# A change to a kernel

A Trainium2 kernel in raw Bass. Each change is traced through the code before it is run; then its result is given, and at the end why.

## The inputs

From the reference program:

~~~python
kernel_name = 'mk_gnn_preln_d4_gnn_r32_960b0e'
~~~

The reference program's inputs, by name, type and shape:

~~~text
x: float32 [3125, 64]
src: int32 [50000]
dst: int32 [50000]
edge_attr_32: float32 [50000, 32]
edge_type_16: int32 [50000]
edge_type_8: int32 [50000]
L0_gnn_weight: float32 [16, 64, 64]
L1_gnn_W_l: float32 [64, 64]
L1_gnn_b_l: float32 [64]
L1_gnn_W_r: float32 [64, 64]
L2_gnn_w1: float32 [160, 64]
L2_gnn_b1: float32 [64]
L2_gnn_w2: float32 [64, 64]
L2_gnn_b2: float32 [64]
L2_gnn_w3: float32 [128, 64]
L2_gnn_b3: float32 [64]
L2_gnn_w4: float32 [64, 64]
L2_gnn_b4: float32 [64]
L2_gnn_gamma: float32 [64]
L2_gnn_beta: float32 [64]
L3_gnn_rule_ids: int32 [4]
L3_gnn_W_r: float32 [8, 64, 64]
L3_gnn_Wq_w: float32 [64, 64]
L3_gnn_Wq_bias: float32 [64]
L3_gnn_Wk_w: float32 [192, 64]
L3_gnn_Wk_bias: float32 [64]
L3_gnn_rule_emb: float32 [32, 64]
L3_gnn_bias: float32 [64]
L3_gnn_ln_g: float32 [64]
L3_gnn_ln_b: float32 [64]
~~~

## The kernel

This version passes the check below. Parts that the changes do not touch are left out, as marked.

~~~python
import concourse.bass as bass
from concourse import mybir
from contextlib import ExitStack
P = 128
SG = 8
def network(nc, a, out, N, E):
    fp32, i32, bf16 = mybir.dt.float32, mybir.dt.int32, mybir.dt.bfloat16
    ALU, ACT = mybir.AluOpType, mybir.ActivationFunctionType
    AX = mybir.AxisListType.X
    PE_ = mybir.EngineType.PE
    SP_ = mybir.EngineType.SP
    DVE_, ACT_ = mybir.EngineType.DVE, mybir.EngineType.Activation
    D = a["x"].shape[1]
    ED = a["edge_attr_32"].shape[1]
    R0 = a["L0_gnn_weight"].shape[0]
    R3 = a["L3_gnn_W_r"].shape[0]
    NR = a["L3_gnn_rule_ids"].shape[0]
    TE = -(-E // P)
    TN = -(-N // P)
    SLOTS = -(-(TE + TN - 1) // (2 * SG)) * 2 * SG
    G = SLOTS // SG
    SC = -(-SLOTS // P)
    NT = TN + 1
    assert NT % 2 == 0 and SLOTS - (TE + TN - 1) <= 1 and G % 2 == 0
    M = NT // 2
    C = NT * D
    ELAST = E - (TE - 1) * P
    NLAST = N - (TN - 1) * P
    EPS = 1e-5
    ctx = ExitStack()
    with ctx:
        def sb(name, shape, dt=fp32):
            return ctx.enter_context(nc.sbuf_tensor(name, shape, dt))
        def sem(name):
            return ctx.enter_context(nc.semaphore(name))
        def dram(name, shape, dt=fp32):
            return nc.dram_tensor(name, shape, dt, kind="Internal").ap()
# ... lines 38 to 46 left out
        src_d = dram("tile_source", (SC * P, P))
        W = D + 1
        PIECES = (16, 16, 12, 8)
        FIRST = [sum(PIECES[:c]) for c in range(len(PIECES))]
        START = [SG * f for f in FIRST]
        ROWS_OF = [SG * n for n in PIECES]
        flat = sb("flat", [P, SLOTS * D])
        values = flat[:, 0:2 * P * W].rearrange("p (s d) -> p s d", d=W)
        taken = [0]
        def early(rows_, shape, dt=fp32):
            n = 1
            for k in shape:
                n *= k
            x = flat[0:rows_, taken[0]:taken[0] + n]
            taken[0] += n
            assert taken[0] <= SLOTS * (D - 3)
            if dt != fp32:
                x = x.bitcast(dt)
            if len(shape) == 1:
                return x
            names = "abcd"[:len(shape)]
            return x.rearrange(f"p ({' '.join(names)}) -> p {' '.join(names)}", **dict(zip(names, shape)))
        PLACES = 64
        got = early(P, [PLACES * W])
        ident = sb("ident", [P, P])
# ... lines 72 to 75 left out
        iota_node = sb("iota_node", [P, NT])
# ... lines 77 to 93 left out
        ROWS = ["L1_gnn_b_l", "L2_gnn_b1", "L2_gnn_b3", "L2_gnn_b4", "L2_gnn_gamma", "L2_gnn_beta",
# ... lines 95 to 102 left out
        def row(name, t0=0, t1=NT):
            return rows[:, ROWS.index(name), :].unsqueeze(1).broadcast_to([P, t1 - t0, D])
# ... lines 105 to 133 left out
        uT = early(P, [M, P])
# ... lines 135 to 138 left out
        RING = 4
        TG = -(-TE // SG)
        TRING = PLACES // SG
        got0 = got.rearrange("p (t d) -> p t d", d=W)
# ... lines 143 to 149 left out
        ea = ea_room.rearrange("p (b k) -> p b k", b=2)
        src_oh_at = taken[0]
        eaT = early(P, [2, 2, P])
        msg = sb("msg", [P, 2, SG, D])
        stage = early(P, [4, R0 * D])
        ea_rows = stage.rearrange("p b k -> p (b k)")
        assert P * ED == 4 * R0 * D
        base = sb("base", [P, SC * P])
        rule_e = sb("rule_e", [P, P, NR])
        pack = early(P, [SC, 4, P], i32)
        dprev = early(P, [SC, P], i32)
        dnext = early(P, [SC, P], i32)
        work = [early(P, [SC, P]) for _ in range(3)]
        drel_rows = early(P, [SC, P // 2]).bitcast(bf16)
        ps = ctx.enter_context(nc.psum_tensor("ps", [P, 4096], fp32))
        acc = ps[:, 0:2048]
        aux = ps[:, 2048:4096]
        tp = [ps[:, 2048:2560], ps[:, 2560:3072]]
# ... lines 168 to 177 left out
        PICK, CH, ON_DVE = 4, 5, 3
        BINS, BIN = 7, CH * PICK * P // 2
        assert TN % CH == 0 and src_oh_at + BINS * BIN <= taken[0] and (2 * PICK + PICK) * P <= M * P
        src_oh = flat[:, src_oh_at:src_oh_at + BINS * BIN].bitcast(bf16).rearrange("p (q t k) -> p q t k", q=BINS, t=CH)
        src_far = uT.rearrange("p m k -> p (m k)")[:, 2 * PICK * P:3 * PICK * P].bitcast(bf16).rearrange("p (a k) -> p a k", a=CH - ON_DVE)
        src_row = uT.rearrange("p m k -> p (m k)")[:, 0:2 * PICK * P].rearrange("p (b k) -> p b k", b=2)
        top, fore, back = [sb(name, [P, P]) for name in ("top", "fore", "back")]
        carry_f = sb("carry_f", [1, P + 1])
        carry_b = sb("carry_b", [1, P + 1])
        carry_col = sb("carry_col", [P, 2])
        drop = sb("drop", [1, 1])
        drop_b = sb("drop_b", [P, 1])
        rescale = sb("rescale", [P, NT])
# ... lines 191 to 195 left out
        PAIRS = ("wk1", "w1a", "w1b", "w3a", "wq", "wl", "wr", "w23", "w4", "centre")
# ... lines 197 to 204 left out
        HALVES = ((0, 16), (16, NT))
        assert 8 < M <= 16 and M * P + 2 * NR * M <= 2048
        def pair(name):
            return paired[:, PAIRS.index(name), :]
        def part(x, t0, t1):
            return x[:, t0:t1, :]
        PITCH, SHIFT = 73, 3
        assert all((SHIFT + PITCH * n) // 512 == (SHIFT + PITCH * n + W - 1) // 512 for n in range(NT)) and SHIFT + PITCH * NT <= 2048
        mixed = acc[:, SHIFT:SHIFT + PITCH * NT].rearrange("p (t d) -> p t d", d=PITCH)
        QR = D + NR
        AT3 = 1536 + 4 * SC
        WIDE, ASIDE = 127, 56
        LAST = SC - 1
        KEPT = (PIECES[LAST - 1] * SG) * W
# ... lines 219 to 221 left out
        def room_of(n):
            return SHIFT + PITCH * n - ASIDE * (n % 7 == 6)
        assert ASIDE <= WIDE - W and all(room_of(n) // 512 == (room_of(n) + WIDE - 1) // 512 for n in range(NT))
        qr_ps = [ps[:, 2048 + 1024 * k:2048 + 1024 * (k + 1)].rearrange("p (q s c) -> p q s c", q=2, s=4) for k in range(2)]
        assert QR <= P
        picked_ps = [aux[:, 1024 * q:1024 * q + 256 * PICK].rearrange("p (k c) -> p k c", k=PICK)[:, :, 0:3 * D].rearrange("p k (a d) -> p k a d", a=3)
                     for q in range(2)]
        room = [ps[:, 2048 + 512 * k:2048 + 512 * (k + 1)] for k in range(4)]
        def tiles(x):
            return x[:, 0:C].rearrange("p (t d) -> p t d", t=NT)
        S = {}
        def s(name):
            if name not in S:
                S[name] = sem(name)
            return S[name]
        for name in ("init", "const", "scratch", "x_in", "weights", "dst_in", "dve"):
            s(name)
        tile_gat = [s(f"tiles_gathered{b}") for b in range(TRING)]
        drows = [s("drow_in0"), s("drow_in1")]
        srcs = [s("src_in0"), s("src_in1")]
        eas = [s("ea_in0"), s("ea_in1")]
        tab = [s(f"table_out{b}") for b in range(4)]
        INIT, INIT_W = 6, 4
        assert G % RING == 0
        def loaded(engine, row_, largest):
            _, values_ = nc.values_load_multi_w_load_instructions(
                row_, engines=[engine], min_val=0, max_val=largest,
                skip_runtime_bounds_check_because="counted on the chip from the destinations")
            return values_
        def slot_tiles(engine, g):
            return loaded(engine, slot_row[0:1, g, 0, :], NT - 1)
        def slot_places(engine, g):
            return loaded(engine, slot_row[0:1, g, 1, :], (PLACES - 1) * W)
        def slot_places3(engine, g):
            return loaded(engine, slot_row[0:1, g, 2, :], (PLACES - 1) * 2 * D)
        def tiles_in(k):
            return min(SG, TE - k * SG)
        PICKS = 22
        def picks_of(k):
            return PICK if k % 2 and 1 <= k // 2 <= PICKS else 0
        def tiles_landed(eng, l, k):
            b = k % TRING
            def gathered_in(n, q):
                return tiles_in(q) - (picks_of(q) if n == 1 else 0)
            of_layers = sum(gathered_in(n, q) for n in range(l) for q in range(b, TG, TRING))
            eng.wait_ge(tile_gat[b], 16 * (of_layers + sum(gathered_in(l, q) for q in range(b, k + 1, TRING))))
        EARLY = 6
        TAKE_EA = (12, 22, 32, 42)
        def groups(eng, step):
            for g in range(G):
                step(g, g % RING, G - g)
        BIG, FAR = 1e38, 2.0 ** 20
        def chunk(eng, c, step):
            for lg in range(PIECES[c]):
                step(FIRST[c] + lg, lg, lg % RING, PIECES[c] - lg)
        def summed(c, lg, left):
            if c == 0:
                return []
            if c == 1:
                return [lg]
            if c == 2:
                once = PIECES[c] - RING
                return [FIRST[c - 1] + lg] if lg < once else [FIRST[c - 1] + once + 2 * (lg - once) + k for k in range(2)]
            return [FIRST[c - 1] + 2 * lg + k for k in range(2)] if 2 * lg < PIECES[c - 1] else []
        def half_of(c, lg, b, left, k):
            return b % 2 if c < 2 or (c == 2 and left > RING) else k
        assert PIECES == (16, 16, 12, 8) and sum(PIECES) == G and SC == 4 and RING == 4
        NW = 0
        block = ctx.enter_context(nc.Block())
        WEIGHTS = []
        def weight(dst, src):
            WEIGHTS.append((dst, src))
# ... lines 294 to 315 left out
        NW = 16 * len(WEIGHTS)
        SCR = 16 * 13
        @block.sync
        def _(sp):
# ... lines 320 to 328 left out
                sp.dma_start(tile_pack[:, j, 0:SC - 1, :], a[name][0:(SC - 1) * P * P].rearrange("(c p k) -> p c k", p=P, k=P)).then_inc(s("tiles_in"), 16)
                sp.dma_start(tile_pack[0:TE - 1 - (SC - 1) * P, j, SC - 1, :],
                             a[name][(SC - 1) * P * P:full].rearrange("(p k) -> p k", k=P)).then_inc(s("tiles_in"), 16)
                sp.dma_start(tile_pack[TE - 1 - (SC - 1) * P:TE - (SC - 1) * P, j, SC - 1, 0:ELAST], a[name][full:E].unsqueeze(0)).then_inc(s("tiles_in"), 16)
# ... lines 333 to 341 left out
            def table_out(l, n, b, table):
                sp.wait_ge(s("tabA"), NT * l + n + 1)
                sp.wait_ge(s("tabB"), NT * l + n + 1)
                sp.dma_start(table[bass.ds(n * P, P), :], stage[:, b, :]).then_inc(tab[b], 16)
            def tables_out(l, table):
                for n in range(NT):
                    table_out(l, n, n % 4, table)
# ... lines 349 to 352 left out
            sp.dma_start(ea_d[0:E, :].rearrange("(p k) d -> p (k d)", p=16), a["edge_attr_32"].rearrange("(p k) d -> p (k d)", p=16)).then_inc(s("ea_scratch"), 16)
            sp.dma_start(ea_d[E:TE * P, :].rearrange("n d -> (n d)").unsqueeze(0), zeros[0:1, :].unsqueeze(1).broadcast_to([1, (TE * P - E) * ED // 512, 512])).then_inc(s("ea_scratch"), 16)
            sp.wait_ge(s("work"), 1)
            for c in range(SC):
                sp.dma_start(drel_d[START[c]:START[c] + ROWS_OF[c], :], drel_rows[0:ROWS_OF[c], c, :]).then_inc(s("drel_out"), 16)
            sp.wait_ge(s("tile_work"), 1)
            sp.dma_start(src_d.rearrange("(c p) k -> p c k", p=P), src_rows).then_inc(s("src_out"), 16)
            sp.wait_ge(s("src_out"), 16)
            sp.wait_ge(s("drel_out"), 16 * SC)
# ... lines 362 to 364 left out
            def plain_table(src_, table, signal, count):
                for k, (t0, t1) in enumerate(HALVES):
                    sp.wait_ge(s(signal), count + k)
                    sp.dma_start(table[t0 * P:t1 * P, :].rearrange("(t p) d -> p t d", p=P), part(src_, t0, t1)).then_inc(s("plain_table_out"), 16)
            def src_in(q, b):
                first = (q + 1) * 2 * SG + 2 * SG - PICK
                sp.dma_start(src_row[:, b], src_d[first:first + PICK, :].rearrange("t k -> (t k)").unsqueeze(0).broadcast_to([P, PICK * P])).then_inc(srcs[b], 16)
            sp.wait_ge(s("tables_made"), 1)
            for q in range(2):
                src_in(q, q)
            plain_table(h[:], table1_d, "h", 3)
            for q in range(2, PICKS):
                sp.wait_ge(s("src_used"), BINS + TN // CH * (q - 1))
                src_in(q, q % 2)
            plain_table(u, table2_d, "plain_table", 1)
            def ea_in(g, b):
                sp.wait_ge(s("eaT_ps"), g + 1)
                sp.dma_start(ea[:, b, :].rearrange("e (s d) -> e s d", s=SG), ea_slot_d[g * SG:(g + 1) * SG, :].rearrange("s (e d) -> e s d", d=ED)).then_inc(eas[b], 16)
            def drow_in(k, g, b):
                sp.wait_ge(s("ohT"), k * G + g + 1)
                sp.dma_start(drow[:, b], drel_d[bass.ds(g * SG, SG), :].rearrange("t k -> (t k)").unsqueeze(0).broadcast_to([P, SG * P])
                             .rearrange("p (s k) -> p s k", s=SG)).then_inc(drows[b], 16)
            sp.wait_ge(s("ea_slot_out"), 16 * SC)
            for g in range(G):
                drow_in(0, g, g % 2)
                ea_in(g, g % 2)
            tables_out(1, table3_d)
            for g in range(G):
                drow_in(1, g, g % 2)
            sp.wait_ge(s("x_done"), 1)
            sp.dma_start(out[0:HALVES[0][1] * P, :].rearrange("(t p) d -> p t d", p=P), part(xs, *HALVES[0])).then_inc(s("stored"), 16)
            sp.wait_ge(s("x_done"), 2)
            sp.dma_start(out[HALVES[1][0] * P:(TN - 1) * P, :].rearrange("(t p) d -> p t d", p=P), xs[:, HALVES[1][0]:TN - 1, :]).then_inc(s("stored"), 16)
            sp.dma_start(out[(TN - 1) * P:N, :], xs[0:NLAST, TN - 1, :]).then_inc(s("stored"), 16)
            sp.wait_ge(s("stored"), 48)
        @block.gpsimd
        def _(pool):
            nc.gpsimd.iota(iota_n[:], pattern=[[1, P]], base=0, channel_multiplier=0, allow_small_or_imprecise_dtypes=True).then_inc(s("const"), 1)
            nc.gpsimd.iota(iota_tile[:], pattern=[[P, SC]], base=0, channel_multiplier=1, allow_small_or_imprecise_dtypes=True).then_inc(s("const"), 1)
            for c in range(SC):
                nc.gpsimd.iota(iota_slot[:, c:c + 1], pattern=[[1, 1]], base=START[c], channel_multiplier=1, allow_small_or_imprecise_dtypes=True).then_inc(s("const"), 1)
            nc.gpsimd.iota(iota_p[:], pattern=[[1, 1]], base=0, channel_multiplier=1, allow_small_or_imprecise_dtypes=True).then_inc(s("const"), 1)
            nc.gpsimd.iota(iota_node[:], pattern=[[P, NT]], base=0, channel_multiplier=1, allow_small_or_imprecise_dtypes=True).then_inc(s("const"), 1)
            nc.gpsimd.memset(ident[:], 0.0).then_inc(s("ident0"), 1)
            pool.wait_ge(s("ident0"), 1)
            nc.gpsimd.affine_select(out=ident[:], in_=ident[:], compare_op=ALU.not_equal, fill=1.0, base=0,
                                    pattern=[[-1, P]], channel_multiplier=1).then_inc(s("const"), 1)
            pool.wait_ge(s("init"), INIT)
            dflat = dst_d.rearrange("t k -> (t k)")
            pool.dma_start(dflat[0:1].unsqueeze(0), fill_i[0:1, 0:1]).then_inc(s("scratch_fill"), 16)
            pool.dma_start(dflat[E + 1:(TE + 1) * P].unsqueeze(0), fill_i[0:1, 0:(TE + 1) * P - E - 1]).then_inc(s("scratch_fill"), 16)
            pool.wait_ge(s("scratch_fill"), 32)
            pool.wait_ge(s("scratch"), SCR)
# ... lines 418 to 423 left out
                nc.gpsimd.indirect_dma_start(dprev[0:n, c, :], None, dst_d[:, :], at_).then_inc(s("packed"), 16)
                nc.gpsimd.indirect_dma_start(dnext[0:n, c, :], None, dst_d[:, :], at_, element_offset=2).then_inc(s("packed"), 16)
            pool.wait_ge(s("tables_made"), 1)
            for b in range(4):
                pool.wait_ge(tab[b], 16 * len(range(b, NT, 4)))
            def gather_tiles(l, k, table, dest, idx):
                for t in range(k * SG, k * SG + tiles_in(k) - (picks_of(k) if l == 1 else 0)):
                    at_ = bass.IndirectOffsetOnAxis(ap=idx[:, t:t + 1], axis=0)
                    nc.gpsimd.indirect_dma_start(dest(t % PLACES), None, table, at_).then_inc(tile_gat[k % TRING], 16)
            for g in range(TG):
                if g >= TRING:
                    pool.wait_ge(s("used"), g - TRING + 3 + 3)
                gather_tiles(0, g, table0_d.rearrange("n (r d) -> (n r) d", d=D), lambda p: got0[:, p, 0:D], tile_idx0)
                if g in TAKE_EA:
# ... lines 438 to 447 left out
            for g in range(TG):
                if g >= TRING:
                    pool.wait_ge(s("used"), G + g - TRING + 3 + 3)
                gather_tiles(1, g, table1_d[:, :], lambda p: got0[:, p, 0:D], tile_idx1)
            pool.wait_ge(s("plain_table_out"), 64)
            for g in range(TG):
                if g >= TRING:
                    pool.wait_ge(s("edge_sum"), g - TRING + 3 + 2)
                gather_tiles(2, g, table2_d[:, :], lambda p: got0[:, p, 0:D], tile_idx1)
            for b in range(4):
                pool.wait_ge(tab[b], 32 * len(range(b, NT, 4)))
            got3 = flat[:, RING3:RING3 + PLACES * 2 * D].rearrange("p (t d) -> p t d", d=2 * D)
            for k in range(TG):
# ... lines 461 to 463 left out
                if k >= TRING:
                    pool.wait_ge(s("scored"), k - TRING + 3 + 3)
                    pool.wait_ge(s("values"), k - TRING + 3 + 1)
                gather_tiles(3, k, table3_d.rearrange("n (r d) -> (n r) d", d=2 * D), lambda p: got3[:, p, :], tile_idx3)
        @block.vector
        def _(dve):
            V = nc.vector
            chain = [0]
            def link(ins):
                chain[0] += 1
                ins.then_inc(s("dve"), 1)
                dve.wait_ge(s("dve"), chain[0])
# ... lines 476 to 482 left out
            def stage_free(eng, l, n):
                before = l * len(range(n % 4, NT, 4)) + n // 4
                if before:
                    eng.wait_ge(tab[n % 4], 16 * before)
            def table_half(n):
                dve.wait_ge(s("tab_ps"), 2 * n + 1)
                stage_free(dve, 0, n)
                V.tensor_copy(stage[:, n % 4, 0:512], acc[:, (n % 2) * 1024:(n % 2) * 1024 + 512]).then_inc(s("tabA"), 1)
            sums, squares = [0], [0]
            def centred(x, t0, t1):
                link(V.tensor_reduce(mean[:, t0:t1], part(x, t0, t1), AX, ALU.add))
                link(V.tensor_scalar(mean[:, t0:t1], mean[:, t0:t1], 1.0 / D, None, ALU.mult))
                V.tensor_tensor(part(v, t0, t1), part(x, t0, t1), mean[:, t0:t1].unsqueeze(2).broadcast_to([P, t1 - t0, D]), ALU.subtract).then_inc(s("centred"), 1)
            def deviation(between=None):
                for t0, t1 in HALVES:
                    squares[0] += 1
                    dve.wait_ge(s("squared"), squares[0])
                    link(V.tensor_reduce(var[:, t0:t1], part(u, t0, t1), AX, ALU.add))
                V.tensor_scalar(var[:], var[:], 1.0 / D, EPS, ALU.mult, ALU.add).then_inc(s("var"), 1)
                sums[0] += 1
                if between:
                    between()
                dve.wait_ge(s("std"), sums[0])
                link(V.reciprocal(std[:], std[:]))
            def each(x, t0, t1):
                return x[:, t0:t1].unsqueeze(2).broadcast_to([P, t1 - t0, D])
            def rectified():
                deviation()
                for t0, t1 in HALVES:
                    V.scalar_tensor_tensor(part(h, t0, t1), part(v, t0, t1), 0.0, each(std, t0, t1), ALU.max, ALU.mult).then_inc(s("h"), 1)
# ... lines 513 to 537 left out
            dve.wait_ge(s("tiles_in"), 16 * 9)
# ... lines 539 to 599 left out
            def onehots(g, b):
                for j in range(SG):
                    last = V.tensor_scalar(oh[:, b, j, :], iota_n[:], drel[:, bass.ds(g * SG + j, 1)], None, ALU.is_equal)
                last.then_inc(s("oh"), 1)
            def onehots_T(k, g, b):
                dve.wait_ge(drows[b], (k * G // 2 + 1) * 16 + (g - b) * 8)
                V.tensor_scalar(ohT[:, b], drow[:, b], iota_p[:, 0:1], None, ALU.is_equal).then_inc(s("ohT"), 1)
            def first_layer():
                for g in range(G):
                    dve.wait_ge(s("used"), g + 1)
                    onehots(g, g % 2)
            def sources(q, b):
                dve.wait_ge(srcs[b], 8 * (q - b) + 16)
                for c in range(TN // CH):
                    m = TN // CH * q + c
                    dve.wait_ge(s("src_used"), m + 1)
                    for k in range(ON_DVE):
                        one = V.tensor_scalar(src_oh[:, m % BINS, k, :], src_row[:, b], iota_node[:, CH * c + k:CH * c + k + 1], None, ALU.is_equal)
                        if k < ON_DVE - 1:
                            link(one)
                    one.then_inc(s("src_oh"), 1)
                    dve.wait_ge(s("src_oh"), TN // CH * q + c + 1)
            def picked(q, b):
                dve.wait_ge(s("src_used"), BINS + TN // CH * (q + 1))
                first = ((q + 1) * 2 * SG + 2 * SG - PICK) % PLACES
                V.tensor_reduce(got0[:, first:first + PICK, 0:D], picked_ps[b].rearrange("p k a d -> p k d a"), AX, ALU.add).then_inc(s("picked"), 1)
            def mean_layer():
                for i in range(G // 2):
                    q = i
                    if q < PICKS:
                        sources(q, q % 2)
                    dve.wait_ge(s("used"), G + 2 * i + 1)
                    onehots(2 * i, 0)
                    if q < PICKS:
                        picked(q, q % 2)
                    dve.wait_ge(s("used"), G + 2 * i + 2)
                    onehots(2 * i + 1, 1)
# ... lines 637 to 645 left out
            def blocks(name, ps_):
                for q in range(2):
                    hf = slice(q * D, (q + 1) * D)
                    link(V.tensor_copy(pair(name)[hf, hf], ps_[hf]))
            def less_mean(x):
                link(V.tensor_reduce(mean_col, x, AX, ALU.add))
                link(V.tensor_scalar(mean_col, mean_col, 1.0 / D, None, ALU.mult))
                link(V.tensor_scalar(x, x, mean_col[:, 0:1], None, ALU.subtract))
# ... lines 654 to 694 left out
            link(V.tensor_copy(h_parts[:, 1], h_rest))
            V.tensor_tensor(h_parts[:, 2], h_rest, h_parts[:, 1], ALU.subtract).then_inc(s("qn"), 1)
            for b in range(4):
                dve.wait_ge(tab[b], 16 * len(range(b, NT, 4)))
# ... lines 699 to 724 left out
                dve.wait_ge(s("node_mm"), 9 + k)
                V.tensor_tensor(part(pre2, t0, t1), part(pre2, t0, t1), part(tiles(acc), t0, t1), ALU.add).then_inc(s("update_in"), 1)
            for k, (t0, t1) in enumerate(HALVES):
                dve.wait_ge(s("node_mm"), 11 + k)
                V.tensor_tensor(part(h, t0, t1), part(tiles(aux), t0, t1), row("L2_gnn_b4", t0, t1), ALU.add).then_inc(s("update_in"), 1)
            link(V.tensor_tensor(xs[:], xs[:], row("L2_gnn_beta"), ALU.add))
            def before2(g, b):
                dve.wait_ge(s("eb_ps"), g + 1)
                onehots_T(0, g, b)
                dve.wait_ge(s("used"), 2 * G + g + 1)
                onehots(g, b)
            def step2(g, b, left):
                if left > 1:
                    before2(g + 1, (b + 1) % 2)
                dve.wait_ge(s("eb_ps"), g + 3)
                if g < TG:
                    tiles_landed(dve, 2, g)
                place = slot_places(DVE_, g)
                for j in range(SG):
                    last = V.tensor_tensor(msg[:, b % 2, j, :], eb[b % 2][:, j * D:(j + 1) * D], got[:, bass.ds(place[j], D)], ALU.add)
                last.then_inc(s("edge_sum"), 1)
            dve.sem_inc(s("edge_sum"), 1)
            before2(0, 0)
            groups(dve, step2)
            dve.wait_ge(s("used"), 2 + 3 * G)
            t0, t1 = HALVES[0]
            V.tensor_copy(part(u, t0, t1), part(tiles(acc), t0, t1)).then_inc(s("u"), 1)
            for k, (t0, t1) in enumerate(HALVES):
                dve.wait_ge(s("node_mm"), 13 + k)
# ... lines 754 to 763 left out
            for n in range(NT):
                dve.wait_ge(s("node_mm"), 17 + (n >= HALVES[1][0]))
                stage_free(dve, 1, n)
                V.tensor_tensor(stage[:, n % 4, :].rearrange("p (r q d) -> p r q d", q=2, d=D)[:, :, 1, :],
                                aux[:, n * D:(n + 1) * D].unsqueeze(1).broadcast_to([P, R3, D]), rel_key[:], ALU.add).then_inc(s("tabA"), 1)
            for k, (t0, t1) in enumerate(HALVES):
                dve.wait_ge(s("node_mm"), 19 + k)
                V.tensor_tensor(qn[:, t0:t1, 0:D], part(tiles(aux), t0, t1), row("L3_gnn_Wq_bias", t0, t1), ALU.add).then_inc(s("qn"), 1)
            V.tensor_tensor(qn[:, :, D:QR], aux[:, M * P:M * P + NT * NR].rearrange("p (t r) -> p t r", r=NR),
                            bqk.unsqueeze(1).broadcast_to([P, NT, NR]), ALU.add).then_inc(s("qn"), 1)
            def before3(g, b):
                dve.wait_ge(s("qr_ps"), g + 1)
                onehots_T(1, g, b)
# ... lines 777 to 789 left out
            def weights_of(w, b):
                dve.wait_ge(s("used"), 3 * G + w + 1)
                for j in range(SG):
                    last = V.tensor_scalar(oh[:, b % 2, j, :], iota_n[:], drel[:, bass.ds(w * SG + j, 1)], base[:, bass.ds(w * SG + j, 1)], ALU.is_equal, ALU.mult)
                last.then_inc(s("oh"), 1)
            def last_weights_of(k):
                w = FIRST[LAST] + k
                dve.wait_ge(s("used"), 3 * G + (w + 1 if k < 2 else FIRST[LAST] + 2 if k < 4 else w - 1))
                for j in range(SG):
                    last = V.tensor_scalar((oh, ohT)[k % 4 // 2][:, k % 2, j, :], iota_n[:], drel[:, bass.ds(w * SG + j, 1)], base[:, bass.ds(w * SG + j, 1)], ALU.is_equal, ALU.mult)
                last.then_inc(s("oh"), 1)
            def step3(c):
                def step(g, lg, b, left):
                    if left > 1:
                        before3(g + 1, (b + 1) % 2)
                    for k, w in enumerate(summed(c, lg, left)):
                        weights_of(w, half_of(c, lg, b, left, k))
                    score(g, lg, b)
                return step
# ... lines 809 to 868 left out
        def _(act):
            A = nc.scalar
            roots, moved, squares = [0], [0], [0]
            def root():
                for t0, t1 in HALVES:
                    squares[0] += 1
                    act.wait_ge(s("centred"), squares[0])
                    A.activation(part(u, t0, t1), part(v, t0, t1), ACT.Square).then_inc(s("squared"), 1)
                roots[0] += 1
                act.wait_ge(s("var"), roots[0])
                A.activation(std[:], var[:], ACT.Sqrt).then_inc(s("std"), 1)
            def take_transposed(dest):
                for m in range(0, M, 4):
                    n = min(4, M - m)
                    act.wait_ge(s("T_ps"), moved[0] + 1)
                    A.copy(dest[:, m:m + n, :], tp[moved[0] % 2][:, 0:n * P].rearrange("p (m k) -> p m k", m=n)).then_inc(s("T_sb"), 1)
                    moved[0] += 1
            def stage_free(l, n):
                before = l * len(range(n % 4, NT, 4)) + n // 4
                if before:
                    act.wait_ge(tab[n % 4], 16 * before)
            root()
            take_transposed(hT)
            for n in range(NT):
                stage_free(0, n)
                at_ = (n % 2) * 1024
                if n == EARLY:
                    act.wait_ge(s("tabA"), EARLY)
                if n >= EARLY:
                    act.wait_ge(s("tab_ps"), 2 * n + 1)
                    A.copy(stage[:, n % 4, 0:512], acc[:, at_:at_ + 512]).then_inc(s("tabA"), 1)
                act.wait_ge(s("tab_ps"), 2 * n + 2)
                A.copy(stage[:, n % 4, 512:1024], acc[:, at_ + 512:at_ + 1024]).then_inc(s("tabB"), 1)
            root()
            take_transposed(hT)
            act.wait_ge(s("qn"), 1)
            act.wait_ge(s("stage_over"), 1)
            for q in range(PICKS):
                act.wait_ge(srcs[q % 2], 8 * (q - q % 2) + 16)
                for c in range(TN // CH):
                    m = TN // CH * q + c
                    act.wait_ge(s("src_used"), m + 1)
                    if m:
                        act.wait_ge(s("src_oh_act"), m)
                    for k in range(ON_DVE, CH):
                        t = CH * c + k
                        last = A.activation(src_far[:, k - ON_DVE], src_row[:, q % 2], ACT.Square, bias=iota_node[:, t:t + 1], scale=-1.0)
                    last.then_inc(s("src_far"), 1)
                    act.wait_ge(s("src_far"), m + 1)
                    for k in range(ON_DVE, CH):
                        last = A.activation(src_oh[:, m % BINS, k, :], src_far[:, k - ON_DVE], ACT.Relu, bias=1.0, scale=-1.0)
                    last.then_inc(s("src_oh_act"), 1)
            take_transposed(uT)
            for k, (t0, t1) in enumerate(HALVES):
                act.wait_ge(s("elu_in"), 1 + k)
                A.activation(part(v, t0, t1), part(v, t0, t1), ACT.Exp).then_inc(s("elu_exp"), 1)
            root()
            take_transposed(hT)
            def take_ea(g, b):
                act.wait_ge(s("eaT_ps"), g + 3)
                act.wait_ge(s("eb_ps"), g + 1)
                A.copy(eaT[:, b % 2], tp[b % 2][:, 0:2 * P].rearrange("p (q k) -> p q k", q=2)).then_inc(s("eaT_sb"), 1)
            def step2(g, b, left):
                if left > 2:
                    take_ea(g + 2, b)
                act.wait_ge(s("edge_sum"), g + 2)
                A.activation(msg[:, b % 2], msg[:, b % 2], ACT.Silu).then_inc(s("silu"), 1)
            take_ea(0, 0)
            take_ea(1, 1)
            groups(act, step2)
            act.wait_ge(s("used"), 2 + 3 * G)
            t0, t1 = HALVES[1]
            A.copy(part(u, t0, t1), part(tiles(acc), t0, t1)).then_inc(s("u_second"), 1)
            take_transposed(uT)
            for k, (t0, t1) in enumerate(HALVES):
                act.wait_ge(s("silu_in"), 1 + k)
                A.activation(part(u, t0, t1), part(v, t0, t1), ACT.Silu).then_inc(s("silu_out"), 1)
            take_transposed(uT)
# ... lines 947 to 949 left out
            for n in range(NT):
                act.wait_ge(s("tab_ps"), 2 * NT + n + 1)
                stage_free(1, n)
                A.copy(stage[:, n % 4, :].rearrange("p (r q d) -> p r q d", q=2, d=D)[:, :, 0, :],
                       acc[:, (n % 4) * 512:(n % 4) * 512 + 512].rearrange("p (r d) -> p r d", d=D)).then_inc(s("tabB"), 1)
            def step3(c):
                def step(g, lg, b, left):
# ... lines 957 to 959 left out
                    if c == 2:
                        act.wait_ge(s("used"), 3 * G + g - 2 * PIECES[0] + 3)
                    if c == LAST:
                        to = padded_rows[:, lg * SG:(lg + 1) * SG, 0:D]
# ... lines 964 to 969 left out
            for c in range(SC):
                n = ROWS_OF[c]
                if c == LAST:
                    act.wait_ge(s("used"), 2 + 3 * G + FIRST[LAST - 1])
                    A.copy(flat[:, KEPT:KEPT + WIDE - W], zeros[:, 0:WIDE - W])
                    for lg in range(PIECES[LAST]):
                        A.copy(padded_rows[:, lg * SG:(lg + 1) * SG, W:WIDE], zeros[:, 0:SG * (WIDE - W)].rearrange("p (s d) -> p s d", s=SG))
                    A.activation(padded_rows[:, :, D:W], zeros[:, 0:ROWS_OF[LAST]].unsqueeze(2), ACT.Copy, bias=1.0).then_inc(s("padding"), 1)
                chunk(act, c, step3(c))
                act.wait_ge(s("exp_in"), c + 1)
                if c:
                    A.activation(drop[:], drop[:], ACT.Exp, scale=float(D) ** -0.5).then_inc(s("drop"), 1)
# ... lines 982 to 984 left out
        def _(pe):
            T = nc.tensor
            moved, mms = [0], [0]
            LATE = 18
            pe.sem_inc(s("used"), 2)
            pe.sem_inc(s("eaT_ps"), 2)
            pe.sem_inc(s("eb_ps"), 2)
# ... lines 992 to 998 left out
            def node_transposes(src, *ready):
                for m in range(0, M, 4):
                    if m in (0, HALVES[1][0] // 2):
                        pe.wait_ge(*ready[m > 0])
                    if moved[0] >= 2:
                        pe.wait_ge(s("T_sb"), moved[0] - 1)
                    for j in range(m, min(M, m + 4)):
                        last = T.transpose(tp[moved[0] % 2][:, (j - m) * P:(j - m + 1) * P], part(src, 2 * j, 2 * j + 2).rearrange("p t d -> p (t d)"), ident[:])
                    last.then_inc(s("T_ps"), 1)
                    moved[0] += 1
            def node_products(dest, lhs, w, more=None):
                for k, (t0, t1) in enumerate(HALVES):
                    pe.wait_ge(s("T_sb"), moved[0] - (2, 0)[k])
                    for m in range(t0 // 2, t1 // 2):
                        last = T.matmul(dest[:, m * P:(m + 1) * P], lhs[:, m, :], w, start=True, stop=True)
                        if more is not None:
                            last = T.matmul(dest[:, M * P + 2 * NR * m:M * P + 2 * NR * (m + 1)], lhs[:, m, :], more, start=True, stop=True)
                    last.then_inc(s("node_mm"), 1)
            def both(name, count):
                return (s(name), count), (s(name), count + 1)
# ... lines 1019 to 1031 left out
            def clear_sums():
                for c in range(4):
                    T.matmul(acc[:, 512 * c:512 * c + 512], zeros[:, 0:P], zeros[:], start=True, stop=True, skip_group_check=True)
            def sum_into_nodes(b, n, rows_):
                for j in range(SG):
                    last = T.matmul(acc[:, bass.ds(n[j] * D, D)], oh[:, b, j, :], rows_[:, j, :], start=False, stop=True, skip_group_check=True)
                last.then_inc(s("used"), 1)
            def pick(q, b):
                pe.wait_ge(s("picked"), q + 1)
                for c in range(TN // CH):
                    m = TN // CH * q + c
                    pe.wait_ge(s("src_oh"), m + 1)
                    pe.wait_ge(s("src_oh_act"), m + 1)
                    for k in range(CH):
                        t = CH * c + k
                        for j in range(PICK):
                            last = T.matmul(picked_ps[b][:, j], src_oh[:, m % BINS, k, j * P:(j + 1) * P], h_parts[:, :, t, :],
                                            start=(t == 0 and j % 2 == 0), stop=(t == TN - 1), skip_group_check=True)
                    last.then_inc(s("src_used"), 1)
# ... lines 1051 to 1079 left out
            def rows_to_columns(j, rows_, first):
                for c in range(SC):
                    last = T.transpose(aux[:, 512 * j + first[c]:512 * j + first[c] + P], rows_[:, c, :], ident[:])
                last.then_inc(s("work_T"), 1)
# ... lines 1084 to 1104 left out
            pe.wait_ge(s("bounds"), 2)
            T.matmul(aux[:, 1536:1536 + 2 * SC], low_T[:].broadcast_to([2 * SC, P]), ident[0:2 * SC, 0:2 * SC], start=True, stop=True).then_inc(s("bounds_ps"), 1)
            gathered_sums(0)
            node_transposes(h[:], *both("h", 3))
# ... lines 1109 to 1123 left out
            T.matmul(aux[:, 1600:1600 + D], b2_col.broadcast_to([D, P]), w3b, start=True, stop=True)
            T.matmul(aux[:, 1664:1664 + NR], wk3[:].rearrange("p q d -> p (q d)"), ruleT[:], start=True, stop=True).then_inc(s("prep_ps"), 1)
            pe.wait_ge(s("prep"), 2)
            T.matmul(aux[:, 1024:1024 + NR], wqT, key_rule[:], start=True, stop=True)
            T.matmul(aux[:, 1024 + NR:1024 + 2 * NR], bq_col.broadcast_to([D, P]), key_rule[0:D, :], start=True, stop=True).then_inc(s("prep_ps"), 1)
            pe.wait_ge(s("prep"), 3)
            node_products(aux, hT, pair("wr"))
# ... lines 1131 to 1139 left out
            pe.wait_ge(s("target_part"), 2)
            node_products(aux, hT, pair("centre"))
            pe.wait_ge(s("update_in"), 2)
            clear_sums()
            pe.wait_ge(s("update_in"), 4)
            def ea_T(g, b):
                pe.wait_ge(eas[b % 2], 16 + (g - b % 2) * 8)
                for q in range(2):
                    last = T.transpose(tp[b % 2][:, q * P:(q + 1) * P], ea[:, b % 2, q * P:(q + 1) * P], ident[:])
                last.then_inc(s("eaT_ps"), 1)
            def edges2(g, b, n):
                pe.wait_ge(s("ohT"), g + 3)
                pe.wait_ge(s("eaT_sb"), g + 1)
                for q in range(2):
                    T.matmul(eb[b % 2][:, 256 * q:256 * q + 256], eaT[:, b % 2, q, :], w1c.rearrange("p s d -> p (s d)"), start=True, stop=False, skip_group_check=True)
                    for j in range(4 * q, 4 * q + 4):
                        last = T.matmul(eb[b % 2][:, j * D:(j + 1) * D], ohT[:, b % 2, j, :], v[:, bass.ds(n[j], 1), :].rearrange("p t d -> p (t d)"), start=False, stop=True, skip_group_check=True)
                last.then_inc(s("eb_ps"), 1)
            tiles_of = {0: slot_tiles(PE_, 0)}
            def step2(g, b, left):
                n = tiles_of.pop(g)
                if left > 1:
                    n_next = tiles_of[g + 1] = slot_tiles(PE_, g + 1)
                if left > 2:
                    pe.wait_ge(s("eaT_sb"), g + 1)
                    ea_T(g + 2, b + 2)
                if left > 1:
                    pe.wait_ge(s("edge_sum"), g + 1)
                    edges2(g + 1, b + 1, n_next)
                pe.wait_ge(s("oh"), 2 * G + g + 1)
                pe.wait_ge(s("silu"), g + 1)
                sum_into_nodes(b % 2, n, msg[:, b % 2])
# ... lines 1172 to 1188 left out
            def query(g, b, n):
                pe.wait_ge(s("ohT"), G + g + 3)
                pe.wait_ge(s("prod"), g + 1)
                for j in range(SG):
                    last = T.matmul(qr_ps[g % 2][:, j // 4, j % 4], ohT[:, b % 2, j, :], qn_room[:, bass.ds(n[j] * QR, P)], start=True, stop=True)
                last.then_inc(s("qr_ps"), 1)
            def weigh(w, lw, b, n=None):
                n = n or slot_tiles(PE_, w)
                pe.wait_ge(s("oh"), 3 * G + w + 1)
                pe.wait_ge(s("values"), w + 1)
                for j in range(SG):
                    last = T.matmul(acc[:, bass.ds(n[j] * PITCH + SHIFT, W)], oh[:, b % 2, j, :], values[:, bass.ds(lw * SG + j, 1), :].rearrange("p s d -> p (s d)"),
                                    start=False, stop=True, skip_group_check=True)
                last.then_inc(s("used"), 1)
            def step3(c):
                def step(g, lg, b, left):
                    n = slot_tiles(PE_, g)
                    earlier = [(w, slot_tiles(PE_, w)) for w in summed(c, lg, left)]
                    query(g, b, n)
                    for k, (w, n_w) in enumerate(earlier):
                        weigh(w, w if c < 3 else w - 2 * PIECES[0], half_of(c, lg, b, left, k), n_w)
                return step
# ... lines 1211 to 1242 left out
INS = ["x", "src", "dst", "edge_attr_32", "edge_type_16", "edge_type_8", "L0_gnn_weight", "L1_gnn_W_l", "L1_gnn_b_l", "L1_gnn_W_r",
# ... lines 1244 to 1246 left out
def kernel(**inputs):
    import numpy as np
    import concourse.bacc as bacc
    from concourse.bass_utils import run_bass_kernel_spmd as run
    nc = bacc.Bacc("TRN2", target_bir_lowering=False, num_devices=1)
    arrays = {name: np.ascontiguousarray(inputs[name]) for name in INS}
    a = {name: nc.dram_tensor(name, v.shape, mybir.dt.from_np(v.dtype), kind="ExternalInput").ap() for name, v in arrays.items()}
    N, E = arrays["x"].shape[0], arrays["src"].shape[0]
    out = nc.dram_tensor("out", arrays["x"].shape, mybir.dt.float32, kind="ExternalOutput").ap()
    network(nc, a, out, N, E)
    return run(nc, [arrays], core_ids=[0]).results[0]["out"]
~~~

## The check

Each version is built for the chip and then run in the instruction-level simulator with its race detector on. The run must end, and the outputs must be finite and agree with the reference within bounds. A version can fail by a data race, a semaphore race, a deadlock, NaN or inf, wrong values, a read of memory that it has not written, or a refusal by the build. The simulator fills memory that was never written with NaN and refuses most reads of bytes that still belong to an earlier tile.

## Change 1, to the kernel above

~~~diff
--- before.py
+++ after.py
@@ -156,8 +156,10 @@
         assert P * ED == 4 * R0 * D
         base = sb("base", [P, SC * P])
         rule_e = sb("rule_e", [P, P, NR])
+        pack_at = taken[0]
         pack = early(P, [SC, 4, P], i32)
         dprev = early(P, [SC, P], i32)
+        rest_at = taken[0]
         dnext = early(P, [SC, P], i32)
         work = [early(P, [SC, P]) for _ in range(3)]
         drel_rows = early(P, [SC, P // 2]).bitcast(bf16)
@@ -181,6 +183,14 @@
         src_oh = flat[:, src_oh_at:src_oh_at + BINS * BIN].bitcast(bf16).rearrange("p (q t k) -> p q t k", q=BINS, t=CH)
         src_far = uT.rearrange("p m k -> p (m k)")[:, 2 * PICK * P:3 * PICK * P].bitcast(bf16).rearrange("p (a k) -> p a k", a=CH - ON_DVE)
         src_row = uT.rearrange("p m k -> p (m k)")[:, 0:2 * PICK * P].rearrange("p (b k) -> p b k", b=2)
+        PICK2, BINS2 = 2, 6
+        assert BINS2 * CH * PICK2 * P // 2 <= 4 * R0 * D and 3 * C // 2 <= SC * 4 * P + SC * P and C <= 4 * SC * P
+        src_oh2 = stage.rearrange("p b k -> p (b k)")[:, 0:BINS2 * CH * PICK2 * P // 2].bitcast(bf16).rearrange("p (q t k) -> p q t k", q=BINS2, t=CH)
+        u_parts = flat[:, pack_at:pack_at + 3 * C // 2].bitcast(bf16).rearrange("p (a t d) -> p a t d", a=3, d=D)
+        u_rest = flat[:, rest_at:rest_at + C].rearrange("p (t d) -> p t d", d=D)
+        row_room = uT.rearrange("p m k -> p (m k)")
+        src_row2 = row_room[:, 0:2 * PICK2 * P].rearrange("p (b k) -> p b k", b=2)
+        src_far2 = row_room[:, 2 * PICK2 * P:3 * PICK2 * P].bitcast(bf16).rearrange("p (a k) -> p a k", a=CH - ON_DVE)
         top, fore, back = [sb(name, [P, P]) for name in ("top", "fore", "back")]
         carry_f = sb("carry_f", [1, P + 1])
         carry_b = sb("carry_b", [1, P + 1])
@@ -226,6 +236,8 @@
         assert QR <= P
         picked_ps = [aux[:, 1024 * q:1024 * q + 256 * PICK].rearrange("p (k c) -> p k c", k=PICK)[:, :, 0:3 * D].rearrange("p k (a d) -> p k a d", a=3)
                      for q in range(2)]
+        picked2_ps = aux[:, 512:512 + 256 * PICK2].rearrange("p (k c) -> p k c", k=PICK2)[:, :, 0:3 * D].rearrange("p k (a d) -> p k a d", a=3)
+        ea_tp = [aux[:, 256 * k:256 * (k + 1)] for k in range(2)]
         room = [ps[:, 2048 + 512 * k:2048 + 512 * (k + 1)] for k in range(4)]
         def tiles(x):
             return x[:, 0:C].rearrange("p (t d) -> p t d", t=NT)
@@ -239,6 +251,7 @@
         tile_gat = [s(f"tiles_gathered{b}") for b in range(TRING)]
         drows = [s("drow_in0"), s("drow_in1")]
         srcs = [s("src_in0"), s("src_in1")]
+        srcs2 = [s("src2_in0"), s("src2_in1")]
         eas = [s("ea_in0"), s("ea_in1")]
         tab = [s(f"table_out{b}") for b in range(4)]
         INIT, INIT_W = 6, 4
@@ -259,12 +272,17 @@
         PICKS = 22
         def picks_of(k):
             return PICK if k % 2 and 1 <= k // 2 <= PICKS else 0
+        PICKS2 = 23
+        def picks2_of(k):
+            return PICK2 if k % 2 and 1 <= k // 2 <= PICKS2 else 0
+        def first_picked2(q):
+            return (q + 1) * 2 * SG + 2 * SG - PICK2
+        def left_to_pool(l, k):
+            return tiles_in(k) - (0, picks_of(k), picks2_of(k), 0)[l]
         def tiles_landed(eng, l, k):
             b = k % TRING
-            def gathered_in(n, q):
-                return tiles_in(q) - (picks_of(q) if n == 1 else 0)
-            of_layers = sum(gathered_in(n, q) for n in range(l) for q in range(b, TG, TRING))
-            eng.wait_ge(tile_gat[b], 16 * (of_layers + sum(gathered_in(l, q) for q in range(b, k + 1, TRING))))
+            of_layers = sum(left_to_pool(n, q) for n in range(l) for q in range(b, TG, TRING))
+            eng.wait_ge(tile_gat[b], 16 * (of_layers + sum(left_to_pool(l, q) for q in range(b, k + 1, TRING))))
         EARLY = 6
         TAKE_EA = (12, 22, 32, 42)
         def groups(eng, step):
@@ -384,10 +402,18 @@
                 sp.wait_ge(s("ohT"), k * G + g + 1)
                 sp.dma_start(drow[:, b], drel_d[bass.ds(g * SG, SG), :].rearrange("t k -> (t k)").unsqueeze(0).broadcast_to([P, SG * P])
                              .rearrange("p (s k) -> p s k", s=SG)).then_inc(drows[b], 16)
+            def src2_in(q, b):
+                if q >= 2:
+                    sp.wait_ge(s("src2_used"), TN // CH * (q - 1))
+                sp.dma_start(src_row2[:, b], src_d[first_picked2(q):first_picked2(q) + PICK2, :].rearrange("t k -> (t k)").unsqueeze(0).broadcast_to([P, PICK2 * P])).then_inc(srcs2[b], 16)
             sp.wait_ge(s("ea_slot_out"), 16 * SC)
+            for q in range(2):
+                src2_in(q, q)
             for g in range(G):
                 drow_in(0, g, g % 2)
                 ea_in(g, g % 2)
+                if g % 2 and 2 <= g // 2 + 2 < PICKS2:
+                    src2_in(g // 2 + 2, g // 2 % 2)
             tables_out(1, table3_d)
             for g in range(G):
                 drow_in(1, g, g % 2)
@@ -427,7 +453,7 @@
             for b in range(4):
                 pool.wait_ge(tab[b], 16 * len(range(b, NT, 4)))
             def gather_tiles(l, k, table, dest, idx):
-                for t in range(k * SG, k * SG + tiles_in(k) - (picks_of(k) if l == 1 else 0)):
+                for t in range(k * SG, k * SG + left_to_pool(l, k)):
                     at_ = bass.IndirectOffsetOnAxis(ap=idx[:, t:t + 1], axis=0)
                     nc.gpsimd.indirect_dma_start(dest(t % PLACES), None, table, at_).then_inc(tile_gat[k % TRING], 16)
             for g in range(TG):
@@ -728,15 +754,41 @@
                 dve.wait_ge(s("node_mm"), 11 + k)
                 V.tensor_tensor(part(h, t0, t1), part(tiles(aux), t0, t1), row("L2_gnn_b4", t0, t1), ALU.add).then_inc(s("update_in"), 1)
             link(V.tensor_tensor(xs[:], xs[:], row("L2_gnn_beta"), ALU.add))
+            link(V.tensor_copy(u_parts[:, 0], u))
+            link(V.tensor_tensor(u_rest, u, u_parts[:, 0], ALU.subtract))
+            link(V.tensor_copy(u_parts[:, 1], u_rest))
+            V.tensor_tensor(u_parts[:, 2], u_rest, u_parts[:, 1], ALU.subtract).then_inc(s("u_parts"), 1)
+            def sources2(q, b):
+                dve.wait_ge(srcs2[b], 8 * (q - b) + 16)
+                for c in range(TN // CH):
+                    m = TN // CH * q + c
+                    if m >= BINS2:
+                        dve.wait_ge(s("src2_used"), m + 1 - BINS2)
+                    for k in range(ON_DVE):
+                        one = V.tensor_scalar(src_oh2[:, m % BINS2, k, :], src_row2[:, b], iota_node[:, CH * c + k:CH * c + k + 1], None, ALU.is_equal)
+                        if k < ON_DVE - 1:
+                            link(one)
+                    one.then_inc(s("src2_oh"), 1)
+                    dve.wait_ge(s("src2_oh"), m + 1)
+            def picked2(q):
+                dve.wait_ge(s("src2_used"), TN // CH * (q + 1))
+                first = first_picked2(q) % PLACES
+                V.tensor_reduce(got0[:, first:first + PICK2, 0:D], picked2_ps.rearrange("p k a d -> p k d a"), AX, ALU.add).then_inc(s("picked2"), 1)
             def before2(g, b):
                 dve.wait_ge(s("eb_ps"), g + 1)
                 onehots_T(0, g, b)
                 dve.wait_ge(s("used"), 2 * G + g + 1)
                 onehots(g, b)
             def step2(g, b, left):
+                if g % 2 == 0 and g // 2 < PICKS2:
+                    sources2(g // 2, g // 2 % 2)
                 if left > 1:
                     before2(g + 1, (b + 1) % 2)
+                if g % 2 and g // 2 < PICKS2:
+                    picked2(g // 2)
                 dve.wait_ge(s("eb_ps"), g + 3)
+                if picks2_of(g):
+                    dve.wait_ge(s("picked2"), g // 2)
                 if g < TG:
                     tiles_landed(dve, 2, g)
                 place = slot_places(DVE_, g)
@@ -924,13 +976,31 @@
                 A.activation(part(v, t0, t1), part(v, t0, t1), ACT.Exp).then_inc(s("elu_exp"), 1)
             root()
             take_transposed(hT)
+            def sources2(q, b):
+                act.wait_ge(srcs2[b], 8 * (q - b) + 16)
+                for c in range(TN // CH):
+                    m = TN // CH * q + c
+                    if m >= BINS2:
+                        act.wait_ge(s("src2_used"), m + 1 - BINS2)
+                    if m:
+                        act.wait_ge(s("src2_oh_act"), m)
+                    for k in range(ON_DVE, CH):
+                        t = CH * c + k
+                        last = A.activation(src_far2[:, k - ON_DVE], src_row2[:, b], ACT.Square, bias=iota_node[:, t:t + 1], scale=-1.0)
+                    last.then_inc(s("src2_far"), 1)
+                    act.wait_ge(s("src2_far"), m + 1)
+                    for k in range(ON_DVE, CH):
+                        last = A.activation(src_oh2[:, m % BINS2, k, :], src_far2[:, k - ON_DVE], ACT.Relu, bias=1.0, scale=-1.0)
+                    last.then_inc(s("src2_oh_act"), 1)
             def take_ea(g, b):
                 act.wait_ge(s("eaT_ps"), g + 3)
                 act.wait_ge(s("eb_ps"), g + 1)
-                A.copy(eaT[:, b % 2], tp[b % 2][:, 0:2 * P].rearrange("p (q k) -> p q k", q=2)).then_inc(s("eaT_sb"), 1)
+                A.copy(eaT[:, b % 2], ea_tp[b % 2].rearrange("p (q k) -> p q k", q=2)).then_inc(s("eaT_sb"), 1)
             def step2(g, b, left):
                 if left > 2:
                     take_ea(g + 2, b)
+                if g % 2 == 0 and g // 2 < PICKS2:
+                    sources2(g // 2, g // 2 % 2)
                 act.wait_ge(s("edge_sum"), g + 2)
                 A.activation(msg[:, b % 2], msg[:, b % 2], ACT.Silu).then_inc(s("silu"), 1)
             take_ea(0, 0)
@@ -1145,7 +1215,7 @@
             def ea_T(g, b):
                 pe.wait_ge(eas[b % 2], 16 + (g - b % 2) * 8)
                 for q in range(2):
-                    last = T.transpose(tp[b % 2][:, q * P:(q + 1) * P], ea[:, b % 2, q * P:(q + 1) * P], ident[:])
+                    last = T.transpose(ea_tp[b % 2][:, q * P:(q + 1) * P], ea[:, b % 2, q * P:(q + 1) * P], ident[:])
                 last.then_inc(s("eaT_ps"), 1)
             def edges2(g, b, n):
                 pe.wait_ge(s("ohT"), g + 3)
@@ -1155,8 +1225,24 @@
                     for j in range(4 * q, 4 * q + 4):
                         last = T.matmul(eb[b % 2][:, j * D:(j + 1) * D], ohT[:, b % 2, j, :], v[:, bass.ds(n[j], 1), :].rearrange("p t d -> p (t d)"), start=False, stop=True, skip_group_check=True)
                 last.then_inc(s("eb_ps"), 1)
+            def pick2(q):
+                pe.wait_ge(s("picked2"), q)
+                for c in range(TN // CH):
+                    m = TN // CH * q + c
+                    pe.wait_ge(s("src2_oh"), m + 1)
+                    pe.wait_ge(s("src2_oh_act"), m + 1)
+                    for k in range(CH):
+                        t = CH * c + k
+                        for j in range(PICK2):
+                            last = T.matmul(picked2_ps[:, j], src_oh2[:, m % BINS2, k, j * P:(j + 1) * P], u_parts[:, :, t, :],
+                                            start=(t == 0 and j == 0), stop=(t == TN - 1), skip_group_check=True)
+                    last.then_inc(s("src2_used"), 1)
             tiles_of = {0: slot_tiles(PE_, 0)}
             def step2(g, b, left):
+                if g % 2 == 0 and g // 2 < PICKS2:
+                    if g == 0:
+                        pe.wait_ge(s("u_parts"), 1)
+                    pick2(g // 2)
                 n = tiles_of.pop(g)
                 if left > 1:
                     n_next = tiles_of[g + 1] = slot_tiles(PE_, g + 1)
~~~

### Trace

1. Hunks in order.
- `pack_at`, `rest_at`: record offsets in `flat`.
- `src_oh2` over `stage`; `u_parts` over `pack`+`dprev`; `u_rest` over `dnext`+`work`; `src_row2` and `src_far2` over `uT`.
- `picked2_ps` = `aux[:, 512:1024]`; `ea_tp` = two halves of `aux[:, 0:512]`.
- `srcs2` semaphores; `PICKS2`, `picks2_of`, `left_to_pool`; `tiles_landed` and `gather_tiles` use the new count.
- SP: `src2_in` for q=0,1, then one per odd g.
- DVE: split of `u` into three bf16 parts, `sources2`, `picked2`, an added `picked2` wait.
- ACT: `sources2` after `take_ea` in `step2`; `take_ea` reads `ea_tp`.
- PE: `ea_T` writes `ea_tp`; `pick2` at the top of `step2`.

2. Shapes. `PITCH` 73 with W = D+1, `P * ED == 4 * R0 * D` and the bank asserts fit D=64. PIECES sum to G=52, so SLOTS=416. TN%5==0 with NT even and 8<M<=16 gives TN=25, NT=26, M=13, C=1664. TE is then 391 or 392, and TG=49. This takes R0=16 from the 1024-wide `stage` slots.

3. Do the overlays fit? `src_oh2`: 6*5*2*128/2 = 3840 <= 4096. `u_parts`: 2496 <= 2048+512 = 2560. `u_rest`: 1664 against dnext 512 + work 1536 = 2048. `src_row2` takes 512 floats of `uT` and `src_far2` the next 256, which is 512 bf16 = 2*256. All fit, and the asserts agree.

4. Who used those bytes before? In layer 1 `src_oh` covered `stage` through most of `work`. DVE's last `picked(q, b)` waits for all layer-1 `src_used` increments, so PE has read it. `ea_rows` shares `stage`, but SP waits `ea_slot_out` >= 64 before `src2_in`. `src_row2` replaces `uT` only after SP has waited `plain_table` 1 and 2, whose `u` follows the products that read `uT`. The producer of `u` is partly left out. Its split follows `link(V.tensor_tensor(xs[:], ...))` and node waits; nothing printed contradicts it.

5. Tile indices. `first_picked2(0)` = 30, and `picks2_of(3)` = 2 leaves tiles 30,31 of 24..31 out of the gather. q=10 gives 190,191 (k=23). The last q=22 gives 382,383 (k=47, k//2=23). `step2(g)` with g=2q+3 waits `picked2` >= g//2 = q+1, which `picked2(q)` at g=2q+1 supplied. From q=3 on, the place's previous tile has group 2q-5, needed up to group 2q-2, read by earlier DVE instructions. These counts close.

6. PSUM accumulation. `picked2_ps` is one bank holding two column ranges. Only t=0, j=0 has `start`. Per the Trainium skill's page on PSUM, that clears the bits of the whole bank, so j=1 at t=0 overwrites its own columns and later tiles add. `pick2(q)` waits `picked2` >= q before reusing the bank. The operands are bf16 on both sides with 192 moving columns; legal.

7. Both halves of `ea_tp` lie in one bank. Could PE write one half while ACT reads the other? In steady state PE reaches step g only after `silu` >= g, and ACT issues the copy for g+1 before that Silu, so that copy has ended. In the start-up, `take_ea(0)` needs only `eaT_ps` >= 3, which the first `ea_T` gives, and nothing in `ea_T` holds the second transpose back from that copy. The two calls' surroundings are left out, so their exact order is unknown. A possible bank conflict, not a proved one.

8. Now the order of waits in step 0, starting with PE. `step2(0)` begins with `pe.wait_ge(s("u_parts"), 1)` and `pick2(0)`. `picked2` >= 0 passes. At c=0 it waits `src2_oh` >= 1 and `src2_oh_act` >= 1. Only afterwards come `slot_tiles`, `pe.wait_ge(s("eaT_sb"), g + 1)` and `ea_T(g + 2, b + 2)`, which is `ea_T(2)`.

9. ACT, step 0: `if left > 2: take_ea(g + 2, b)` with left=52, so `take_ea(2, 0)` comes first. It waits `eaT_ps` >= 2+3 = 5. The count starts at 2 (`pe.sem_inc(s("eaT_ps"), 2)`). `take_ea(0)` needs 3 and `take_ea(1)` needs 4, so the prologue transposes 0 and 1 leave it at 4. The fifth unit is `ea_T(2)`, which PE issues in its own step 0.

10. Does ACT produce `src2_oh_act` before that wait? Its only increment is at the end of each c in `sources2`, called in `step2` after `take_ea`. No call stands before `groups(act, step2)`: the printed prologue is just `take_ea(0, 0)` and `take_ea(1, 1)`. So `src2_oh_act` is 0 while ACT stands at `eaT_ps` >= 5.

11. Could something else release it? If the left-out PE prologue already ran `ea_T(2)`, step 0 would transpose 2 again. SP confirms the numbering too: `ea_in(2)` waits `eaT_ps` >= 3, meaning transpose 0 has ended. DVE's `sources2(0)` gives `src2_oh` = 5 without help, but PE needs both counts. The cycle is closed: PE waits in `pick2(0)` for ACT's one-hots, and ACT waits in `take_ea(2)` for the transpose behind `pick2(0)`. Both are in-order instruction streams, so neither can pass its wait.

12. Remaining places, briefly. SP: `src2_in(2)` at g=1 waits `src2_used` >= 5, which never arrives, a consequence. DVE goes on to `onehots` of group 1 and its `edge_sum`, then stands on `src2_used` in `picked2(0)`. Bin reuse (m=6 waits 1, m=9 waits 4) would have been sound.

13. Weighing. The cycle at group 0 of layer 2 holds on every schedule and needs no special timing. The start-up conflict in the shared `ea_tp` bank comes slightly earlier, but rests on left-out lines and on timing. The forecast is a run that stops with PE and ACT waiting on each other.

Verdict before the run: it deadlocks (chance of passing: 4 in 100).

### Result

The version failed with a data race.

~~~text
PsumBankConflict: PSUM bank conflict (core 0): Activation READ(ps) and the earlier PE WRITE(ps) both use PSUM bank 4, partitions 0-31, and nothing orders them: the earlier instruction is PE instruction #3292 and engine Activation is only synchronized with PE instructions through #3290.
Prior Instruction I-39759 :  PE Matmult out=[dt.float32@ps_set+2432:[[4096, 128], [1, 128]]] in=[dt.float32@ident_set:[[128, 128], [1, 128]], dt.float32@flat_set+9872:[[26624, 128], [1, 128]]] start_tensor_calc=True stop_tensor_calc=True is_transpose=True tile_size=(128, 128) tile_position=(0, 0)  update:S[eaT_ps]++1
Current Instruction I-18097 : ACT TensorCopy wait:S[eb_ps]>=1 out=[dt.float32@flat_set+10000:[[26624, 128], [1, 256]]] in=[dt.float32@ps_set+2048:[[4096, 128], [1, 256]]]  update:S[eaT_sb]++1
~~~

## Trying a fix

Step 7 found it: PE #3292 is `ea_T(1)` writing `ps` column 2432, while `take_ea(0)` reads from 2048, all in bank 4; ACT knows PE only through #3290. `ea_T` must await the previous copy. Steps 8 to 11 hold too: ACT's `sources2` must precede `take_ea`.

~~~diff
--- before.py
+++ after.py
@@ -998,8 +998,8 @@
                 A.copy(eaT[:, b % 2], ea_tp[b % 2].rearrange("p (q k) -> p q k", q=2)).then_inc(s("eaT_sb"), 1)
             def step2(g, b, left):
+                if g % 2 == 0 and g // 2 < PICKS2:
+                    sources2(g // 2, g // 2 % 2)
                 if left > 2:
                     take_ea(g + 2, b)
-                if g % 2 == 0 and g // 2 < PICKS2:
-                    sources2(g // 2, g // 2 % 2)
                 act.wait_ge(s("edge_sum"), g + 2)
                 A.activation(msg[:, b % 2], msg[:, b % 2], ACT.Silu).then_inc(s("silu"), 1)
@@ -1214,4 +1214,6 @@
             pe.wait_ge(s("update_in"), 4)
             def ea_T(g, b):
+                if g:
+                    pe.wait_ge(s("eaT_sb"), g)
                 pe.wait_ge(eas[b % 2], 16 + (g - b % 2) * 8)
                 for q in range(2):
~~~

Each `ea_T(g)` now follows copies 0 to g-1. At step 2q, ACT's one-hots need `src2_used` at most 5q-1, supplied by PE's step 2q-2, so the cycle opens. Moving `pick2` behind `ea_T(2)` instead would block, because SP issues `ea_in(2)` after `src2_in(2)`, which waits for `pick2(0)`. The left-out PE prologue and the lifetime of `u` are the remaining risks. Chance of passing: 84 in 100.

The patched version passed the check.

The run confirms that the two edits together give a version that passes; it was not run on a chip. The wait cures the bank fault. From step 1 of the loop on it adds no order, since `silu` already placed the earlier copy first. In step 0 `silu` gives no such order, but there `pick2(0)` waits for `src2_oh_act`, which ACT raises only behind copy 1, so `ea_T(2)` was not free to run beside that copy. So it gives up only the start-up overlap. The `pe.wait_ge(s("eaT_sb"), g + 1)` printed in PE's `step2` is now redundant. The move of `sources2` was not tested alone; it puts ACT's one-hots before the copy.

## Why change 1 failed

The deciding rule, in the check's message and in the Trainium skill's page on PSUM, is that a conflict counts per bank and quadrant, not per address. Before the change `tp[0]` and `tp[1]` gave the two transposes a bank each, so they needed no wait on each other's copy.

The second fault has its own rule: an engine's instructions wait in program order, so an increment placed behind a wait cannot help to release that wait.

A chip would be harmed by the first fault too if the accesses overlap: the same page says that a TensorE write against a ScalarE read in one bank and quadrant raises `PSUM_COLLISION` and mostly returns wrong data.

The trace in hindsight. Step 7 found the pair but closed it as "A possible bank conflict, not a proved one", and step 13 ranked it below the deadlock as resting on timing. The checker judges missing order, not timing. The printed `ea_T` had no wait on `eaT_sb`, and `take_ea(0, 0)` is released by `ea_T(0)` alone.

The cycle of steps 8 to 11 follows from the printed lines, but no run showed it, because the conflict came first. The patched version does not have it: ACT raises `src2_oh_act` before it waits in `take_ea(2, 0)`.

Step 12 is false where it puts DVE in `picked2(0)`. `before2(2, 0)` comes first, and its `onehots_T` waits for `drows[0]` >= 32, whose second load SP, held in `src2_in(2, 0)`, has not issued.

To carry over. When double buffers that had a PSUM bank each are packed into one bank, check from the first trip on that one engine's write to a half and another engine's read of the other half are ordered, by a wait of their own or through another one, wherever they share a quadrant. A run that stops at one fault says nothing about a second fault behind it.
